# A change to a kernel

A Trainium2 kernel in Tile. Each change is traced through the code before it is run; then its result is given, and at the end why.

## The inputs

From the reference program:

~~~python
kernel_name = 'mk_gps_d4_gnn_r16_1f8160'
~~~

The reference program's inputs, by name, type and shape:

~~~text
x: float32 [3125, 256]
src: int32 [50000]
dst: int32 [50000]
edge_weight: float32 [50000]
L0_gnn_W: float32 [256, 256]
L0_gnn_att_src: float32 [4, 64]
L0_gnn_att_dst: float32 [4, 64]
L0_gnn_bias: float32 [256]
L0_gnn_gamma: float32 [256]
L0_gnn_beta: float32 [256]
L0_mix_w_qkv: float32 [256, 768]
L0_mix_b_qkv: float32 [768]
L0_mix_kln_g: float32 [32]
L0_mix_kln_b: float32 [32]
L0_mix_vln_g: float32 [32]
L0_mix_vln_b: float32 [32]
L0_mix_w1: float32 [256, 256]
L0_mix_b1: float32 [256]
L0_mix_w2: float32 [256, 256]
L0_mix_b2: float32 [256]
L0_ffn_gate_w: float32 [256, 8]
L0_ffn_gate_b: float32 [8]
L0_ffn_W1: float32 [8, 256, 512]
L0_ffn_b1: float32 [8, 512]
L0_ffn_W2: float32 [8, 512, 256]
L0_ffn_b2: float32 [8, 256]
L1_gnn_c1_w1: float32 [256, 256]
L1_gnn_c1_b1: float32 [256]
L1_gnn_c1_w2: float32 [256, 256]
L1_gnn_c1_b2: float32 [256]
L1_gnn_c1_g: float32 [256]
L1_gnn_c1_b: float32 [256]
L1_gnn_bn1_g: float32 [256]
L1_gnn_bn1_b: float32 [256]
L1_gnn_c2_w1: float32 [256, 256]
L1_gnn_c2_b1: float32 [256]
L1_gnn_c2_w2: float32 [256, 256]
L1_gnn_c2_b2: float32 [256]
L1_gnn_c2_g: float32 [256]
L1_gnn_c2_b: float32 [256]
L1_gnn_bn2_g: float32 [256]
L1_gnn_bn2_b: float32 [256]
L1_mix_W_qkv: float32 [256, 384]
L1_mix_W_out: float32 [128, 256]
L1_mix_b_out: float32 [256]
L1_ffn_Wg: float32 [256, 8]
L1_ffn_bg: float32 [8]
L1_ffn_bias: float32 [8]
L1_ffn_W1: float32 [8, 256, 512]
L1_ffn_b1: float32 [8, 512]
L1_ffn_W2: float32 [8, 512, 256]
L1_ffn_b2: float32 [8, 256]
L2_gnn_W: float32 [256, 256]
L2_gnn_att_src: float32 [8, 32]
L2_gnn_att_dst: float32 [8, 32]
L2_gnn_bias: float32 [256]
L2_gnn_gamma: float32 [256]
L2_gnn_beta: float32 [256]
L2_mix_W_qkv: float32 [256, 768]
L2_mix_b_qkv: float32 [768]
L2_mix_W_out: float32 [256, 256]
L2_mix_b_out: float32 [256]
L2_ffn_attention_mask: float32 [8, 1, 1, 256]
L2_ffn_wr: float32 [256, 1]
L2_ffn_br: float32 [1]
L2_ffn_w1: float32 [256, 1024]
L2_ffn_b1: float32 [1024]
L2_ffn_w2: float32 [1024, 256]
L2_ffn_b2: float32 [256]
L3_gnn_W1: float32 [256, 512]
L3_gnn_b1: float32 [512]
L3_gnn_W2: float32 [512, 512]
L3_gnn_b2: float32 [512]
L3_gnn_W3: float32 [512, 256]
L3_gnn_b3: float32 [256]
L3_mix_wq: float32 [256, 256]
L3_mix_wk: float32 [256, 256]
L3_mix_wv: float32 [256, 256]
L3_mix_wo: float32 [256, 256]
L3_mix_bo: float32 [256]
L3_mix_ln_k_g: float32 [64]
L3_mix_ln_k_b: float32 [64]
L3_mix_ln_v_g: float32 [64]
L3_mix_ln_v_b: float32 [64]
L3_ffn_Wr: float32 [256, 8]
L3_ffn_br: float32 [8]
L3_ffn_ln_g: float32 [8, 256]
L3_ffn_ln_b: float32 [8, 256]
L3_ffn_W1: float32 [8, 256, 1024]
L3_ffn_b1: float32 [8, 1024]
L3_ffn_W2: float32 [8, 1024, 256]
L3_ffn_b2: float32 [8, 256]
~~~

## The kernel

This version passes the check below. Parts that the changes do not touch are left out, as marked.

~~~python
import math
from contextlib import ExitStack
import concourse.bass as bass
import concourse.tile as tile
from concourse import bass_isa, mybir
from concourse._compat import with_exitstack
from concourse.masks import make_identity
F32 = mybir.dt.float32
BF16 = mybir.dt.bfloat16
I32 = mybir.dt.int32
AF = mybir.ActivationFunctionType
ALU = mybir.AluOpType
AX = mybir.AxisListType
ET = mybir.EngineType
PSUM = bass.MemoryType.PSUM
DRAM = bass.MemoryType.DRAM
P = 128
N = 3125
D = 256
NB = 25
NP = NB * P
LAST = N - (NB - 1) * P
BB = 5
E = 50000
EP, EC = 125, 400
NC = 391
NS = 416
# ... lines 28 to 33 stand in the diff
QS = NS // 4
SUPER = [(s, min(512, NP - s)) for s in range(0, NP, 512)]
IN_RANGE = "a block is how many of 24 comparisons hold: 0..24"
EXPERT_RANGE = "an expert is how many of 7 comparisons hold: 0..7"
PLACE_RANGE = "an expert's first row, and at most 24 blocks more"
def bc(ap, shape):
    idx, full = [], []
    own = list(ap.shape)
    for n in shape:
        if n is None:
            idx.append(slice(None))
            full.append(own.pop(0))
        else:
            idx.append(None)
            full.append(n)
    assert not own
    return ap[tuple(idx)].to_broadcast(full)
class Net:
    def __init__(self, ctx, tc, a, out):
# ... lines 53 to 55 left out
        self.dram = ctx.enter_context(tc.tile_pool(name="dram", bufs=1, space=DRAM))
        self.ident = c.tile([P, P], F32, name="ident")
        make_identity(nc, self.ident)
        self.cols = c.tile([P, P], F32, name="cols")
        nc.gpsimd.iota(self.cols, pattern=[[1, P]], base=0, channel_multiplier=0,
                       allow_small_or_imprecise_dtypes=True)
        self.row = c.tile([P, 1], F32, name="row")
        nc.gpsimd.iota(self.row, pattern=[[0, 1]], base=0, channel_multiplier=1,
                       allow_small_or_imprecise_dtypes=True)
        self.before = c.tile([P, P], F32, name="before")
        nc.vector.tensor_scalar(self.before, self.cols, self.row, None, op0=ALU.is_lt)
        self.earlier = c.tile([P, P], F32, name="earlier")
        nc.vector.tensor_scalar(self.earlier, self.cols, self.row, None, op0=ALU.is_gt)
        self.real = c.tile([P, 1], F32, name="real")
        nc.vector.tensor_scalar(self.real, self.row, float(LAST), None, op0=ALU.is_lt)
        self.low = c.tile([P, NE, NE], F32, name="low")
        nc.gpsimd.iota(self.low, pattern=[[1, NE], [-1, NE]], base=0, channel_multiplier=0,
                       allow_small_or_imprecise_dtypes=True)
        nc.vector.tensor_scalar(self.low, self.low, 0.0, None, op0=ALU.is_gt)
        self.first = c.tile([P, NE], F32, name="first")
        nc.gpsimd.iota(self.first, pattern=[[NP, NE]], base=1, channel_multiplier=0,
                       allow_small_or_imprecise_dtypes=True)
        self.ones = c.tile([P, P], F32, name="ones")
        nc.vector.memset(self.ones, 1.0)
        self.ones3 = c.tile([3, P], BF16, name="ones3")
# ... lines 81 to 93 stand in the diff
                              a["x"][b * P:(b + BB) * P].rearrange("(t p) f -> p t f", p=P))
    def pool(self, name, bufs, space=None, side=None):
        more = {} if space is None else dict(space=space)
        return self.tc.tile_pool(name=name, bufs=bufs, side=side, reuse_waits="tile", **more)
# ... lines 98 to 111 left out
        self.nc.sync.dma_start(t, bass.AP(tensor=w.tensor, offset=w.offset, ap=[[0, P], [1, n]]))
        return t
    def edges(self):
# ... lines 115 to 119 left out
        self.dl_rows, self.lo_rows, self.hi_rows, self.lo2_rows, self.hi2_rows = (
            self.dram.tile([NS, P], BF16, name=n) for n in ("dl_rows", "lo_rows", "hi_rows", "lo2_rows", "hi2_rows"))
        self.marks = self.rc.tile([QS, 3, 4, P], F32, name="marks")
        self.links = self.rc.tile([NE, 2, NS], F32, name="links")
# ... lines 124 to 130 stand in the diff
            flat = self.a["dst"].rearrange("p c -> (p c)")
            nc.scalar.dma_start(nxt[:EP - 1], flat[1:1 + (EP - 1) * EC].rearrange("(p c) -> p c", c=EC))
# ... lines 133 to 136 left out
            ws = p.tile([EP, EC], F32, name="ws")
# ... lines 138 to 150 left out
            nf = p.tile([EP, EC], F32, name="nf")
# ... lines 152 to 161 left out
            with tc.If(unsorted > 0):
                half = self.dram.tile([E, 4], F32, name="half")
                self.sort_by(rec, P, "low", half)
                with self.pool("again", 1) as ap:
# ... lines 166 to 172 stand in the diff
            at = 4 * (P - 1) + 1
            nc.scalar.dma_start(fl[:, 1, :NC - 1], lv[:NC - 1, at:at + 1].rearrange("c o -> o c"))
            nc.scalar.dma_start(fl[:, 1, NC - 1:], listed[E - 1:E, 1:2])
            fli = p.tile([1, 2, NC], I32, name="fli")
# ... lines 177 to 220 left out
            rows = p.tile([n, 3, 4, P], F32, name="rows")
# ... lines 222 to 246 left out
            for i in range(4):
                nc.tensor.matmul(q[:, i * n:(i + 1) * n], b[:, i:i + 1], self.ident[:n, :n], start=True, stop=True)
            nc.vector.tensor_copy(self.blk, q)
# ... lines 250 to 256 stand in the diff
            after = p.tile([n, 4, P], F32, name="after")
            nc.vector.tensor_scalar(after, dl, float(P), None, op0=ALU.is_ge)
# ... lines 259 to 309 left out
            at = p.tile([P, NB, P], F32, name="at")
# ... lines 311 to 341 left out
            after = p.tile([P, P], F32, name="after")
# ... lines 343 to 355 left out
            at = p.tile([EP, EC], F32, name="at")
# ... lines 357 to 360 left out
                place = p2.tile([EP, EC], F32, name="place")
# ... lines 362 to 392 left out
    def tok(self, q, xT, t, w, cols=slice(None), bias=None):
# ... lines 394 to 422 left out
    def feat(self, q, xT, s, n, w, f0, more=()):
# ... lines 424 to 427 left out
    def norm_group(self, p, ps, b, keep_xn=False, each=None, turn=True):
# ... lines 429 to 439 left out
    def norm_x(self, **how):
        with self.pool("ln", 2) as p, self.pool("ln_ps", 3, PSUM) as ps:
            for b in range(0, NB, BB):
                self.norm_group(p, ps, b, **how)
# ... lines 444 to 456 left out
        at = agg.rearrange("p t w -> p (t w)")[:, bass.ds(self.block_of(t, ET.DVE) * w, w)]
# ... lines 458 to 461 left out
    def gather_sum(self, pool, ps, table, w, agg, weighted=False, steps=None):
# ... lines 463 to 469 left out
                    m = pool.tile([P, n, w], F32, name="msg", bufs=7)
# ... lines 471 to 496 left out
    def source_terms(self, pool, al, H, ase, segm):
        nc, tc = self.nc, self.tc
        kk = 2 if H > 4 else 1
        nh = (NB + kk - 1) // kk
        M = nh * H
        lo, hi = ((self.lo_rows, self.hi_rows), (self.lo2_rows, self.hi2_rows))[kk - 1]
        rows = self.dram.tile([H, NS, P], F32, name=f"terms{H}")
# ... lines 504 to 506 left out
        with self.pool("st", 1) as p, self.pool("st2", 2) as p2, \
# ... lines 508 to 525 left out
            own = p.tile([P, 1], I32, name="own")
# ... lines 527 to 622 left out
            for i in range(4):
                r = p.tile([QS, P, H], F32, name="r", bufs=8 // H)
                for h in range(H):
                    nc.vector.scalar_tensor_tensor(r[:, :, h], later[:, i], ov[:, i, h:h + 1], vals[i][:, h, :],
# ... lines 627 to 633 stand in the diff
        wd = self.a[pre + "W"]
        w = pool.tile([P, 2, D + 2 * H], F32, name=pre + "W")
        nc.sync.dma_start(w[:, :, :D], wd.rearrange("(k p) f -> p k f", p=P))
        att = [self.rows(pool, pre + "att_src"), self.rows(pool, pre + "att_dst")]
        bias, gamma = self.rows(pool, pre + "bias"), self.rows(pool, pre + "gamma")
# ... lines 639 to 645 left out
        agg = pool.tile([P, NB, W], F32, name="agg")
        al = pool.tile([P, 2, NB, H], F32, name="al")
        ase = pool.tile([P, NS, H], F32, name="ase")
# ... lines 649 to 656 left out
        self.source_terms(pool, al[:, 0], H, ase, segm)
        mx = pool.tile([P, NB, H], F32, name="mx")
        for t in range(NB):
            nc.gpsimd.indirect_dma_start(out=mx[:, t, :], out_offset=None, in_=segm,
# ... lines 661 to 681 stand in the diff
        state = {}
        heads = agg[:, :, :D].rearrange("p t (h c) -> p t h c", h=H)
        with ExitStack() as own:
            steps = side(own)
# ... lines 686 to 718 left out
            def fetch(g):
                msg = msgs.tile([P, G, W], F32, name="msg")
                for j in range(G):
                    self.gather(msg[:, j, :D], htab, g * G + j)
                state["msg", g] = msg
            def scale(g):
                msg = state["msg", g]
# ... lines 726 to 732 stand in the diff
            def sums(g):
                oh, msg = state.pop(("oh", g)), state.pop(("msg", g))
# ... lines 735 to 752 left out
            for g in range(ng + 1):
# ... lines 754 to 765 left out
                if g:
# ... lines 767 to 772 stand in the diff
            nc.vector.tensor_copy(deg, agg[:, :, D + H])
        if tiny:
            nc.vector.tensor_scalar(ws, agg[:, :, D:D + H], tiny, None, op0=ALU.add)
            nc.vector.reciprocal(ws, ws)
        else:
            nc.vector.reciprocal(ws, agg[:, :, D:D + H])
# ... lines 779 to 785 stand in the diff
                    for h in range(H):
                        nc.scalar.mul(heads[:, t, h, :], heads[:, t, h, :], ws[:, t, h:h + 1])
            o = agg[:, s, :D]
# ... lines 789 to 810 left out
        nc.vector.tensor_reduce(m, v, axis=AX.X, op=ALU.add)
# ... lines 812 to 822 left out
    def through(self, pool, ps, wT, bd, w, own=False):
# ... lines 824 to 839 left out
    def key_values(self, mw, mp, ps, w, bias, gb, hc, bd, nb=BB):
        nc = self.nc
        ng = 512 // hc
# ... lines 843 to 891 left out
        s3 = sv.rearrange("p k (h c) -> p (k h) c", c=hc)
        nc.vector.tensor_tensor(s3, q[:, :D].rearrange("p (h c) -> p h c", c=hc), gvb, ALU.mult)
        nbv = mw.tile([P, hc], F32, name="nbv")
        nc.vector.tensor_scalar(nbv, bv, float(N), None, op0=ALU.mult)
# ... lines 896 to 908 left out
    def mix0(self, mw, own):
        nc, tc = self.nc, self.tc
        mp = own.enter_context(self.pool("mix2", 2))
        mz = own.enter_context(self.pool("mix1", 1))
        ps = own.enter_context(self.pool("mix_ps", 2, PSUM))
        pre = "L0_mix_"
        w = self.weight(mw, pre + "w_qkv")
        bias = self.row_of_three(mw, pre + "b_kv")
        gb = [self.plain(mw, pre + n) for n in ("kln_g", "kln_b")] + [self.rows(mw, pre + n) for n in ("vln_g", "vln_b")]
        bq, b1 = self.plain(mw, pre + "b_q"), self.plain(mw, pre + "b1")
        w1, w2 = self.weight(mw, pre + "w1"), self.weight(mw, pre + "w2")
        bd = mw.tile([P, 2, P], F32, name="bd")
        def steps():
            self.add_rows(mz, "L0_gnn_beta", "L0_mix_b2")
            wT = self.turned(mz, ps, w, 2, "wT")
            yield from self.key_values(mz, mp, ps, w, bias, gb, 32, bd)
            m = self.through(mz, ps, wT, bd, w1, own=True)
            yield
            q = ps.tile([P, 512], F32, name="mm")
            for j in range(2):
                nc.tensor.matmul(q[:, j:j + 1], bd[:, j, :], bq[:, j:j + 1], start=True, stop=True)
            t = mz.tile([P, 2], F32, name="bqd")
            nc.vector.tensor_copy(t, q[:, :2])
            q = ps.tile([P, 512], F32, name="mm")
            for f in range(2):
                for j in range(2):
                    nc.tensor.matmul(q[:, f:f + 1], w1[:, j, f * P:(f + 1) * P], t[:, j:j + 1],
                                     start=(j == 0), stop=(j == 1))
            nc.vector.tensor_tensor(b1, b1, q[:, :2], ALU.add)
            yield
            for s, n in SUPER:
                h = mp.tile([P, 2, 512], F32, name="h")
                for k in range(2):
                    q = ps.tile([P, 512], F32, name="mm")[:, :n]
                    self.feat(q, self.xT, s, n, m, k * P)
                    nc.scalar.activation(h[:, k, :n], q, AF.Gelu, bias=b1[:, k:k + 1])
                yield
                for i in range(n // P):
                    q = ps.tile([P, 512], F32, name="mm")[:, :D]
                    self.tok(q, h, i, w2)
                    self.add_x(s // P + i, q)
                    yield
        return steps()
    def mix1(self, mw, mp, ps):
        nc = self.nc
        pre = "L1_mix_"
# ... lines 955 to 1000 left out
        ps = own.enter_context(self.pool("mix_ps", 2, PSUM))
        pre = "L2_mix_"
        w, wo = self.weight(mw, pre + "W_qkv"), self.weight(mw, pre + "W_out")
        bias, bq, bv = self.row_of_three(mw, pre + "b_qkv"), self.plain(mw, pre + "b_q"), self.plain(mw, pre + "b_v")
# ... lines 1005 to 1030 left out
                s2 = mp.tile([P, 2], F32, name="s2")
# ... lines 1032 to 1111 left out
        pre = "L3_mix_"
# ... lines 1113 to 1127 left out
    def split3(self, pool, src, n, name):
        nc = self.nc
        f = n // P
        v = pool.tile([P, f], F32, name="spv")
        nc.sync.dma_start(v, src.rearrange("(p f) -> p f", p=P))
        parts = pool.tile([P, 3, f], BF16, name="sp3")
        for k in range(3):
            nc.vector.tensor_copy(parts[:, k, :], v)
            if k < 2:
                nc.vector.tensor_tensor(v, v, parts[:, k, :], ALU.subtract)
# ... lines 1138 to 1150 stand in the diff
        if affine is not None:
            lg, lb = (self.plain(p, pre + n) for n in affine)
        head = whole.enter_context(ExitStack())
# ... lines 1154 to 1170 stand in the diff
                xg = r.tile([P, 2, P], F32, name="xg", bufs=4)
                self.to_T(ps, xn[:, i, :], xg)
# ... lines 1173 to 1200 left out
            at = r.tile([P, BB, 2], F32, name="at")
            last = r.tile([P, BB], F32, name="last")
            nc.vector.tensor_reduce(last, pos, axis=AX.X, op=ALU.max)
            both = r.tile([P, BB], F32, name="both")
# ... lines 1205 to 1212 stand in the diff
            nc.vector.tensor_tensor(c, c, pos, ALU.subtract)
            nc.vector.tensor_reduce(cw[:, b:b + BB, 0], c, axis=AX.X, op=ALU.add)
            for i in range(BB):
                n = LAST if b + i == NB - 1 else P
                for k in range(2):
# ... lines 1218 to 1237 stand in the diff
            nf = r1.tile([P, NE], F32, name="nf")
            nc.vector.tensor_copy(nf, ni)
            zero = r1.tile([P, NE], F32, name="zero")
            nc.vector.memset(zero, 0.0)
# ... lines 1242 to 1257 stand in the diff
            ex = r1.tile([1, ES], F32, name="exf")
            nc.vector.memset(ex, 0.0)
            st0 = r1.tile([1, ES], F32, name="st0")
            nc.vector.memset(st0, 0.0)
            for e in range(1, NE):
                s = st[0:1, e:e + 1]
                nc.vector.scalar_tensor_tensor(ex, sl, s, ex, op0=ALU.is_ge, op1=ALU.add)
                t = r.tile([1, ES], F32, name="stt")
# ... lines 1266 to 1271 stand in the diff
            rows_at = p.tile([1, ES], I32, name="rows_at")
            nc.vector.scalar_tensor_tensor(rows_at, ex, float(NP), sl, op0=ALU.mult, op1=ALU.add)
            head.close()
            lp = whole.enter_context(self.pool("mo2", 1, side="right"))
            b2 = lp.tile([3, NE * D], BF16, name="b2")
            nc.sync.dma_start(b2, b2d)
            with self.pool("sl3", 3) as s3, self.pool("sl2", 2) as s2, \
                    self.pool("pt", 1, PSUM) as pt, \
                    self.pool("ph", 2, PSUM) as ph:
                state = {}
                def load(t):
                    at = nc.values_load(rows_at[0:1, t:t + 1], engines=(ET.SP,), min_val=0,
                                        max_val=NE * NP - P, skip_runtime_bounds_check_because=PLACE_RANGE)
# ... lines 1285 to 1294 stand in the diff
                    xe = s2.tile([P, 2, P], F32, name="xe")
                    if affine is None:
                        nc.vector.tensor_copy(xe, q)
                    else:
# ... lines 1299 to 1328 stand in the diff
                    e = d["e"]
                    q = ph.tile([P, D], F32, name="y")
                    nc.tensor.matmul(q, self.ones3, b2[:, bass.ds(e * D, D)], start=True, stop=False)
# ... lines 1332 to 1359 stand in the diff
        m = pool.tile([P, nb], F32, name="m")
        nc.vector.tensor_reduce(m, lg, axis=AX.X, op=ALU.max)
# ... lines 1362 to 1368 left out
        nc.vector.tensor_reduce(s, e, axis=AX.X, op=ALU.add)
        if guard:
            none = pool.tile([P, nb], F32, name="none")
# ... lines 1372 to 1375 left out
    def top2(self, pool, once, v):
        nc, nb, n = self.nc, v.shape[1], v.shape[2]
        other, own = bc(v, [None, None, n, None]), bc(v, [None, None, None, n])
# ... lines 1379 to 1384 left out
        sel = pool.tile([P, nb, n], F32, name="sel")
        nc.vector.tensor_reduce(sel, gt, axis=AX.X, op=ALU.add)
# ... lines 1387 to 1403 stand in the diff
        mv = pool.tile([P, 2, 2], F32, name=name + "mv")
        for k in range(2):
# ... lines 1406 to 1419 left out
        pre = f"L1_gnn_c{i}_"
        w1, w2 = self.weight(pool, pre + "w1"), self.weight(pool, pre + "w2")
        b1, b2 = self.three_of(pool, pre + "b1"), self.plain(pool, pre + "b2")
        g, be = self.plain(pool, pre + "g"), self.plain(pool, pre + "b")
        tab = self.dram.tile([NP, D], F32, name=pre + "tab")
        agg = pool.tile([P, NB, D], F32, name="agg")
# ... lines 1426 to 1433 left out
        self.gather_sum(pool, ps, tab, D, agg, weighted=True, steps=steps)
# ... lines 1435 to 1456 left out
            hT = gw.tile([P, 2, NP], F32, name="hT")
# ... lines 1458 to 1476 left out
    def ffn(self, *args, **more):
        with ExitStack() as whole:
            route, rest = self.mixture(whole, *args, **more)
            for b in range(0, NB, BB):
# ... lines 1481 to 1487 stand in the diff
        with self.pool("mix", 1) as mw:
            with self.pool("gnn", 1) as gw, self.pool("gnn2", 2) as gp:
                self.gat(Pools(gw, gp, GAT_ONE), "L2_gnn_", 8, 0.0, lambda own: self.mix2(mw, own))
    def ffn2(self):
        nc, tc = self.nc, self.tc
# ... lines 1493 to 1502 stand in the diff
                nc.scalar.copy(xn_all[:, b:b + BB, :], xn)
                for i in range(BB):
# ... lines 1505 to 1514 left out
            ids = p.tile([P, NB], I32, name="ids")
            back = p.tile([P, NB], I32, name="backs")
            cw = p.tile([P, NB], F32, name="cw")
            with self.pool("rk", 1) as r, self.pool("rk2", 2) as r2, \
# ... lines 1519 to 1528 left out
                base = r.tile([P, 1], I32, name="base")
# ... lines 1530 to 1543 left out
                    ge = r2.tile([P, nd, NB], F32, name="ge")
# ... lines 1545 to 1585 left out
                at = r.tile([P, NB], F32, name="at")
# ... lines 1587 to 1589 left out
                nc.gpsimd.iota(node, pattern=[[P, NB]], base=KS * P, channel_multiplier=1,
                               allow_small_or_imprecise_dtypes=True)
                nc.vector.tensor_tensor(place, place, node, ALU.subtract)
                nc.vector.tensor_tensor(place, place, sel, ALU.mult)
                nc.vector.tensor_tensor(place, place, node, ALU.add)
# ... lines 1595 to 1601 stand in the diff
                tc.add_to_no_dep_group(pre, s.ins)
            with self.pool("ks", 1) as k1, self.pool("ks2", 2) as k2, \
                    self.pool("ks_ps", 2, PSUM) as ps:
                xs = k1.tile([P, KS, D], F32, name="xs")
                sT = k1.tile([P, 2, KS * P], F32, name="sT")
# ... lines 1607 to 1613 stand in the diff
                    n = min(4, KS - t0)
                    h = k2.tile([P, 8, 512], F32, name="h")
                    for c in range(8):
                        q = ps.tile([P, 512], F32, name="h")[:, :n * P]
                        self.feat(q, sT, t0 * P, n * P, w1, c * P)
                        nc.scalar.activation(h[:, c, :n * P], q, AF.Gelu_apprx_tanh, bias=b1[:, c:c + 1])
                    y = k2.tile([P, 4, D], F32, name="y")
                    for i in range(n):
# ... lines 1622 to 1633 stand in the diff
    def gcn3(self):
        nc, tc = self.nc, self.tc
        with self.pool("gnn", 1) as gw, self.pool("gnn2", 2) as gp:
# ... lines 1637 to 1643 left out
            agg = gw.tile([P, NB, 512], F32, name="agg")
# ... lines 1645 to 1695 left out
    def layer3(self):
# ... lines 1697 to 1703 stand in the diff
        o = self.out
# ... lines 1705 to 1711 stand in the diff
        self.long, self.short, self.names = long, short, names
    def tile(self, shape, dtype, name, **more):
        long = name in self.names or name.startswith("L")
        return (self.long if long else self.short).tile(shape, dtype, name=name, **more)
@with_exitstack
def tile_gps(ctx: ExitStack, tc: tile.TileContext, a: dict, out: bass.AP):
    net = Net(ctx, tc, a, out)
# ... lines 1719 to 1726 stand in the diff
            net.xT = xp.tile([P, 2, NP], F32, name="xT")
            net.layer3()
    net.xT = None
    net.ffn3()
    net.store()
def laid_out(inputs):
# ... lines 1733 to 1759 left out
    a["L3_mix_wqkv"] = np.concatenate([a.pop("L3_mix_" + n).T for n in ("wq", "wk", "wv")], axis=1)
    a["L3_mix_wo"] = a["L3_mix_wo"].T
# ... lines 1762 to 1767 stand in the diff
def kernel(**inputs):
# ... lines 1769 to 1774 left out
    for name, v in laid_out(inputs).items():
        arrays[f"in_{name}"] = v
        args[name] = nc.dram_tensor(f"in_{name}", v.shape, _mybir.dt.from_np(v.dtype), kind="ExternalInput").ap()
# ... lines 1778 to 1782 left out
~~~

## The check

Each version is built for the chip and then run in the instruction-level simulator with its race detector on. The run must end, and the outputs must be finite and agree with the reference within bounds. A version can fail by a data race, a semaphore race, a deadlock, NaN or inf, wrong values, a read of memory that it has not written, or a refusal by the build. The simulator fills memory that was never written with NaN and refuses most reads of bytes that still belong to an earlier tile. Tile gives a tile its slot at its first write; tiles of one tag take their slots in the order in which the code first writes them, while other ready work may be reordered; a deadlock over slots is found when the kernel is built.

## Change 1, to the kernel above

~~~diff
--- before.py
+++ after.py
@@ -28,6 +28,8 @@
 G = 4
 NE = 8
 ES = 56
+DX = D + 4
+MARK = 32768
 EPS = 1e-5
 FAR = 1e6
 LOW = -1e30
@@ -81,13 +83,11 @@
         nc.vector.memset(self.ones3, 1.0)
         self.eps = c.tile([P, 1], F32, name="eps")
         nc.vector.memset(self.eps, EPS)
-        self.sent = self.dram.tile([NE * NP, D], F32, name="sent")
-        self.back = self.dram.tile([ES * P, D], F32, name="back")
-        with self.pool("zeros", 1) as zp:
-            zeros = zp.tile([P, 8 * D], F32, name="zeros")
-            nc.gpsimd.memset(zeros, 0.0)
-            for r in range(0, NE * NP, 8 * P):
-                nc.scalar.dma_start(self.sent[r:r + 8 * P].rearrange("(p k) f -> p (k f)", p=P), zeros)
+        self.sent = self.dram.tile([NE * NP, DX], F32, name="sent")
+        self.back = self.dram.tile([2 * NP + NE * NP + 32 * P, D], F32, name="back")
+        self.goes = c.tile([P, NB, 2], F32, name="goes")
+        nc.gpsimd.iota(self.goes, pattern=[[P, NB], [NP, 2]], base=0, channel_multiplier=1,
+                       allow_small_or_imprecise_dtypes=True)
         self.x = c.tile([P, NB, D], F32, name="x")
         for b in range(0, NB, BB):
             nc.sync.dma_start(self.x[:, b:b + BB, :],
@@ -124,7 +124,7 @@
         self.last = self.rc.tile([P, NB], I32, name="last")
         self.none = self.rc.tile([P, NB], F32, name="none")
         listed = self.dram.tile([NC * P, 4], F32, name="listed")
-        with self.pool("edge", 1) as p:
+        with self.pool("edge", 1, side="right") as p:
             dst = p.tile([EP, EC], I32, name="dst")
             nc.sync.dma_start(dst, self.a["dst"])
             nxt = p.tile([EP, EC], I32, name="nxt")
@@ -166,7 +166,7 @@
                     rec2 = ap.tile([EP, EC, 4], F32, name="rec2")
                     nc.sync.dma_start(rec2, half.rearrange("(p c) f -> p c f", c=EC))
                     self.sort_by(rec2, NB, "high", listed)
-        with self.pool("slot", 1) as p, self.pool("slot_ps", 1, PSUM) as ps:
+        with self.pool("slot", 1, side="right") as p, self.pool("slot_ps", 1, PSUM) as ps:
             fl = p.tile([1, 2, NC], F32, name="fl")
             lv = listed.rearrange("(c e) f -> c (e f)", e=P)
             nc.sync.dma_start(fl[:, 0, :], lv[:, 1:2].rearrange("c o -> o c"))
@@ -250,7 +250,7 @@
             self.runs(rows[:, 1], b)
     def runs(self, dl, b):
         nc, tc, n = self.nc, self.tc, QS
-        with self.pool("run", 1) as p, self.pool("run_ps", 1, PSUM) as ps:
+        with self.pool("run", 1, side="right") as p, self.pool("run_ps", 1, PSUM) as ps:
             reset, pen, later = (self.marks[:, i] for i in range(3))
             before = p.tile([n, 4, P], F32, name="before")
             nc.vector.tensor_scalar(before, dl, 0.0, None, op0=ALU.is_lt)
@@ -627,7 +627,7 @@
                                                    op0=ALU.add, op1=ALU.max)
                 nc.sync.dma_start(segm[i * QS * P:(i + 1) * QS * P].rearrange("(t e) h -> t (e h)", e=P),
                                   r.rearrange("t e h -> t (e h)"))
-    def gat(self, pool, pre, H, tiny, side, deg=None, after=None):
+    def gat(self, pool, pre, H, tiny, side, deg=None, after=None, during=None):
         nc, tc = self.nc, self.tc
         C = D // H
         W = D + H + (deg is not None)
@@ -661,21 +661,24 @@
                                          in_offset=bass.IndirectOffsetOnAxis(ap=self.last[:, t:t + 1], axis=0))
         nc.vector.tensor_tensor(mx, mx, bc(self.none, [None, None, H]), ALU.add)
         nc.vector.tensor_tensor(mx, mx, al[:, 0], ALU.max)
-        dm = pool.tile([P, NB, 2, H], F32, name="dm")
+        dm3 = pool.tile([P, NB, 2, H, 3], BF16, name="dm3")
+        ws = pool.tile([P, NB, H], F32, name="ws")
+        once = ExitStack()
+        op = once.enter_context(self.pool("once", 1))
+        dm = op.tile([P, NB, 2, H], F32, name="dm")
         nc.vector.tensor_copy(dm[:, :, 0, :], al[:, 1])
         nc.vector.tensor_tensor(mx, mx, al[:, 1], ALU.add)
         nc.vector.scalar_tensor_tensor(dm[:, :, 1, :], mx, 0.2, mx, op0=ALU.mult, op1=ALU.max)
-        dm3 = pool.tile([P, NB, 2, H, 3], BF16, name="dm3")
-        left = pool.tile([P, NB, 2, H], F32, name="left")
+        left = op.tile([P, NB, 2, H], F32, name="left")
         for i in range(3):
             v = left if i else dm
             nc.vector.tensor_copy(dm3[..., i], v)
             if i < 2:
                 nc.vector.tensor_tensor(left, v, dm3[..., i], ALU.subtract)
-        ws = pool.tile([P, NB, H], F32, name="ws")
         nc.vector.tensor_tensor(ws, al[:, 0], al[:, 1], ALU.add)
         nc.vector.scalar_tensor_tensor(ws, ws, 0.2, ws, op0=ALU.mult, op1=ALU.max)
         nc.vector.tensor_tensor(ws, ws, dm[:, :, 1, :], ALU.subtract)
+        once.close()
         dmf = dm3.rearrange("p t s h k -> p (t s h k)")
         Z = 2
         ng = NS // G
@@ -726,7 +729,7 @@
                 al_ = state["w", g // Z][:, (g % Z) * G:(g % Z + 1) * G, :]
                 mh = msg[:, :, :D].rearrange("p j (h c) -> p j h c", h=H)
                 nc.vector.tensor_tensor(mh, mh, bc(al_, [None, None, None, C]), ALU.mult)
-                nc.scalar.copy(msg[:, :, D:D + H], al_)
+                nc.vector.tensor_copy(msg[:, :, D:D + H], al_)
                 if deg is not None:
                     nc.vector.memset(msg[:, :, D + H:], 1.0)
                 state["oh", g] = self.one_hot(pool, g)
@@ -767,6 +770,8 @@
                     self.add_group(agg, g - 1, state.pop(("q", g - 1)))
                 if g % 6:
                     next(steps, None)
+                if g < ng and during is not None:
+                    during(g)
             for _ in steps:
                 pass
         if deg is not None:
@@ -779,7 +784,7 @@
         then = after() if after is not None else None
         for b in range(0, NB, BB):
             s = slice(b, b + BB)
-            if H > 4:
+            if H > 4 or b < 2 * BB:
                 nc.vector.tensor_tensor(heads[:, s], heads[:, s], bc(ws[:, s], [None, None, None, C]), ALU.mult)
             else:
                 for t in range(b, b + BB):
@@ -1138,13 +1143,13 @@
         out = self.dram.tile([3, n], BF16, name=name)
         nc.sync.dma_start(out.rearrange("k (p f) -> p k f", p=P), parts)
         return out
-    def mixture(self, whole, pre, names, kind, gate, gate_b, H, act, twice=False, affine=None):
+    def mixture(self, whole, mark, pre, names, kind, gate, gate_b, H, act, twice=False, affine=None):
         nc, tc, a = self.nc, self.tc, self.a
         w1n, b1n, w2n, b2n = (pre + n for n in names)
         nh, nq = H // P, H // 512
+        mark *= MARK
         p = whole.enter_context(self.pool("mo", 1, side="right"))
         ids = p.tile([P, NB, 2], I32, name="ids")
-        idf = p.tile([P, NB, 2], F32, name="idf")
         cw = p.tile([P, NB, 2], F32, name="cw")
         run = p.tile([P, NE], F32, name="run")
         nc.vector.memset(run, 0.0)
@@ -1154,17 +1159,17 @@
         r1 = head.enter_context(self.pool("ro", 1, side="right"))
         r = head.enter_context(self.pool("ro2", 2, side="right"))
         ps = head.enter_context(self.pool("ro_ps", 2, PSUM))
-        xs = r1.tile([P, NB, D], F32, name="xs")
+        xs = r1.tile([P, NB, DX], F32, name="xs")
+        nc.vector.tensor_copy(xs[:, :, D:D + 2], self.goes)
         wg = self.weight(r1, gate)
         bg = self.rows(r1, gate_b[0])
         for nm in gate_b[1:]:
             nc.vector.tensor_add(bg, bg, self.rows(r1, nm))
-        b1 = self.split3(r, a[b1n].rearrange("e h -> (e h)"), NE * H, pre + "b1_3")
         b2d = self.split3(r, a[b2n].rearrange("e h -> (e h)"), NE * D, pre + "b2_3")
         def route(b):
             mv, rs = self.stats(r, lambda i: self.x[:, b + i, :], BB, "ln")
             q = ps.tile([P, BB, NE], F32, name="lg", bufs=1)
-            rows = xs[:, b:b + BB, :]
+            rows = xs[:, b:b + BB, :D]
             xn = r.tile([P, BB, D], F32, name="xn") if twice else rows
             for i in range(BB):
                 self.normed(xn[:, i, :], self.x[:, b + i, :], mv, rs, i)
@@ -1205,8 +1210,8 @@
             nc.vector.tensor_reduce(both, pos, axis=AX.X, op=ALU.add)
             nc.vector.tensor_tensor(at[:, :, 0], both, last, ALU.subtract)
             nc.vector.tensor_copy(at[:, :, 1], last)
-            nc.vector.tensor_scalar(idf[:, b:b + BB, :], at, -1.0, None, op0=ALU.add)
-            nc.vector.tensor_copy(ids[:, b:b + BB, :], idf[:, b:b + BB, :])
+            nc.vector.tensor_scalar(ids[:, b:b + BB, :], at, -1.0, None, op0=ALU.add)
+            nc.vector.tensor_scalar(xs[:, b:b + BB, D + 2:], at, float(mark), None, op0=ALU.add)
             nc.vector.tensor_tensor(pos, pos, bc(last, [None, None, NE]), ALU.is_equal)
             nc.vector.tensor_tensor(pos, pos, c, ALU.mult)
             nc.vector.tensor_reduce(cw[:, b:b + BB, 1], pos, axis=AX.X, op=ALU.add)
@@ -1218,20 +1223,18 @@
                     s = nc.gpsimd.indirect_dma_start(
                         out=self.sent,
                         out_offset=bass.IndirectOffsetOnAxis(ap=ids[:n, b + i, k:k + 1], axis=0),
-                        in_=rows[:n, i, :], in_offset=None)
+                        in_=xs[:n, b + i, :], in_offset=None)
                     if b + i + k:
                         tc.declare_no_dep(s.ins, group=pre, reason="every row has a place of its own")
                     tc.add_to_no_dep_group(pre, s.ins)
         def rest():
             wp = whole.enter_context(self.pool("ew", 1))
-            w1 = wp.tile([P, NE, 2 * H], F32, name="w1")
             w2 = wp.tile([P, NE, nh * D], F32, name="w2")
             for e in range(NE):
-                nc.sync.dma_start(w1[:, e, :].rearrange("p (k f) -> p k f", k=2),
-                                  a[w1n][e].rearrange("(k p) f -> p k f", p=P))
                 nc.sync.dma_start(w2[:, e, :].rearrange("p (k f) -> p k f", k=nh),
                                   a[w2n][e].rearrange("(k p) f -> p k f", p=P))
-            w1f, w2f = w1.rearrange("p e f -> p (e f)"), w2.rearrange("p e f -> p (e f)")
+            w2f = w2.rearrange("p e f -> p (e f)")
+            w1d = a[w1n].rearrange("e d f -> (e d) f")
             ni = r1.tile([P, NE], I32, name="ni")
             nc.vector.tensor_scalar(ni, run, 127.0, None, op0=ALU.add)
             nc.vector.tensor_scalar(ni, ni, 7, None, op0=ALU.logical_shift_right)
@@ -1242,16 +1245,6 @@
             st = r1.tile([P, NE], F32, name="st")
             nc.vector.tensor_tensor_scan(st, nf, zero, 0.0, ALU.add, ALU.add)
             nc.vector.tensor_sub(st, st, nf)
-            step = r1.tile([P, NE - 1], F32, name="step")
-            nc.vector.tensor_scalar(step, nf[:, :NE - 1], float(P), float(NP), op0=ALU.mult, op1=ALU.subtract)
-            back_at = r1.tile([P, NB, 2], F32, name="back_at")
-            nc.vector.tensor_copy(back_at, idf)
-            for e in range(1, NE):
-                t = r.tile([P, NB, 2], F32, name="ge")
-                nc.vector.tensor_scalar(t, idf, float(e * NP), step[:, e - 1:e], op0=ALU.is_ge, op1=ALU.mult)
-                nc.vector.tensor_tensor(back_at, back_at, t, ALU.add)
-            backi = p.tile([P, NB, 2], I32, name="backi")
-            nc.vector.tensor_copy(backi, back_at)
             sl = r1.tile([1, ES], F32, name="sl")
             nc.gpsimd.iota(sl, pattern=[[1, ES]], base=0, channel_multiplier=0,
                            allow_small_or_imprecise_dtypes=True)
@@ -1266,6 +1259,14 @@
                 nc.vector.tensor_scalar(t, sl, s, s, op0=ALU.is_ge, op1=ALU.mult)
                 nc.vector.tensor_tensor(st0, st0, t, ALU.max)
             nc.vector.tensor_sub(sl, sl, st0)
+            place = r1.tile([1, ES], F32, name="place")
+            nc.vector.tensor_scalar(place, sl, float(P), None, op0=ALU.mult)
+            nc.vector.scalar_tensor_tensor(place, ex, float(NP), place, op0=ALU.mult, op1=ALU.add)
+            q = ps.tile([P, ES], F32, name="own", bufs=1)
+            nc.tensor.matmul(q, self.ones[0:1, :], place, start=True, stop=True)
+            own, void = (p.tile([P, ES], F32, name=n) for n in ("own", "void"))
+            nc.vector.tensor_scalar(own, q, self.row, float(1 + mark), op0=ALU.add, op1=ALU.add)
+            nc.vector.tensor_scalar(void, q, self.row, float(2 * NP), op0=ALU.add, op1=ALU.add)
             nc.vector.tensor_scalar(sl, sl, float(NB - 1), float(P), op0=ALU.min, op1=ALU.mult)
             exi = p.tile([1, ES], I32, name="exi")
             nc.vector.tensor_copy(exi, ex)
@@ -1285,10 +1286,12 @@
                     more = (ET.DVE,) if affine is not None else ()
                     e = nc.values_load(exi[0:1, t:t + 1], engines=(ET.PE, ET.SP) + more, min_val=0,
                                        max_val=NE - 1, skip_runtime_bounds_check_because=EXPERT_RANGE)
-                    xr = s3.tile([P, D], F32, name="xr")
+                    xr = s3.tile([P, DX], F32, name="xr", bufs=5)
                     nc.sync.dma_start(xr, self.sent[bass.ds(at, P), :])
-                    br = s3.tile([3, H], BF16, name="br")
-                    nc.sync.dma_start(br, b1[:, bass.ds(e * H, H)])
+                    w1 = s3.tile([P, 2, H], F32, name="w1", bufs=4)
+                    nc.sync.dma_start(w1, w1d[bass.ds(e * D, D), :].rearrange("(k p) f -> p k f", p=P))
+                    br = s3.tile([P, nh], F32, name="br", bufs=4)
+                    nc.sync.dma_start(br, a[b1n][bass.ds(e * P, P), :])
                     q = pt.tile([P, 2, P], F32, name="tx")
                     for k in range(2):
                         nc.tensor.transpose(q[:, k, :], xr[:, k * P:(k + 1) * P], self.ident)
@@ -1299,30 +1302,26 @@
                         for k in range(2):
                             nc.vector.tensor_scalar(xe[:, k, :], q[:, k, :], lg[:, bass.ds(e * 2 + k, 1)],
                                                     lb[:, bass.ds(e * 2 + k, 1)], op0=ALU.mult, op1=ALU.add)
-                    state[t] = dict(e=e, br=br, xe=xe)
+                    o, v = own[:, t:t + 1], void[:, t:t + 1]
+                    to = s3.tile([P, 2], F32, name="to")
+                    nc.vector.tensor_scalar(to, xr[:, D:D + 2], v, None, op0=ALU.subtract)
+                    nc.vector.scalar_tensor_tensor(to, xr[:, D + 2:], o, to, op0=ALU.is_equal, op1=ALU.mult)
+                    toi = s3.tile([P, 1], I32, name="toi", bufs=5)
+                    nc.vector.scalar_tensor_tensor(toi, to[:, 0:1], v, to[:, 1:2], op0=ALU.add, op1=ALU.add)
+                    state[t] = dict(e=e, w1=w1, br=br, xe=xe, to=toi)
                 def first(t):
                     d = state[t]
-                    e = d["e"]
-                    h = s2.tile([P, H], F32, name="h")
+                    hT = s2.tile([P, nh, P], F32, name="hT", bufs=3)
                     for j in range(nq):
-                        q = ph.tile([P, 512], F32, name="h")
-                        nc.tensor.matmul(q, self.ones3, d["br"][:, j * 512:(j + 1) * 512], start=True, stop=False)
-                        for k in range(2):
-                            nc.tensor.matmul(q, d["xe"][:, k, :], w1f[:, bass.ds(e * (2 * H) + (k * H + j * 512), 512)],
-                                             start=False, stop=(k == 1))
-                        nc.scalar.activation(h[:, j * 512:(j + 1) * 512], q, act)
-                    d["h"] = h
-                def turn(t):
-                    d = state[t]
-                    hT = s2.tile([P, nh, P], F32, name="hT")
-                    for j in range(nq):
-                        q = ph.tile([P, 4, P], F32, name="th")
-                        for c in range(4):
-                            nc.tensor.transpose(q[:, c, :], d["h"][:, (4 * j + c) * P:(4 * j + c + 1) * P], self.ident)
-                        if j % 2:
-                            nc.scalar.copy(hT[:, 4 * j:4 * j + 4, :], q)
-                        else:
-                            nc.vector.tensor_copy(hT[:, 4 * j:4 * j + 4, :], q)
+                        q = ph.tile([P, 4, P], F32, name="h", bufs=3)
+                        for i in range(4):
+                            c = 4 * j + i
+                            for k in range(2):
+                                nc.tensor.matmul(q[:, i, :], d["w1"][:, k, c * P:(c + 1) * P],
+                                                 d["xe"][:, k, :], start=(k == 0), stop=(k == 1))
+                        for i in range(4):
+                            c = 4 * j + i
+                            nc.scalar.activation(hT[:, c, :], q[:, i, :], act, bias=d["br"][:, c:c + 1])
                     d["hT"] = hT
                 def second(t):
                     d = state.pop(t)
@@ -1332,28 +1331,36 @@
                     for c in range(nh):
                         nc.tensor.matmul(q, d["hT"][:, c, :], w2f[:, bass.ds(e * (nh * D) + c * D, D)],
                                          start=False, stop=(c == nh - 1))
-                    y = s2.tile([P, D], F32, name="y")
+                    y = s2.tile([P, D], F32, name="y", bufs=3)
                     nc.vector.tensor_copy(y, q)
-                    nc.sync.dma_start(self.back[t * P:(t + 1) * P, :], y)
-                for t in range(ES + 3):
+                    s = nc.gpsimd.indirect_dma_start(
+                        out=self.back, out_offset=bass.IndirectOffsetOnAxis(ap=d["to"][:, 0:1], axis=0),
+                        in_=y, in_offset=None)
+                    if t:
+                        tc.declare_no_dep(s.ins, group=pre + "y", reason="every place has a row of its own")
+                    tc.add_to_no_dep_group(pre + "y", s.ins)
+                for t in range(ES + 2):
                     if t < ES:
                         load(t)
                     if 0 <= t - 1 < ES:
                         first(t - 1)
                     if 0 <= t - 2 < ES:
-                        turn(t - 2)
-                    if 0 <= t - 3 < ES:
-                        second(t - 3)
-            with self.pool("co", 8, side="right") as g:
-                for t in range(NB):
-                    n = LAST if t == NB - 1 else P
-                    for k in range(2):
-                        y = g.tile([P, D], F32, name="yb")
-                        nc.gpsimd.indirect_dma_start(
-                            out=y[:n], out_offset=None, in_=self.back,
-                            in_offset=bass.IndirectOffsetOnAxis(ap=backi[:n, t, k:k + 1], axis=0))
-                        nc.vector.scalar_tensor_tensor(self.x[:n, t, :], y[:n], cw[:n, t, k:k + 1], self.x[:n, t, :],
-                                                       op0=ALU.mult, op1=ALU.add)
+                        second(t - 2)
+            back = self.back[:2 * NP].rearrange("(k t p) f -> p t k f", k=2, p=P)
+            with self.pool("co", 3) as g:
+                for b in range(0, NB, BB):
+                    y = g.tile([P, BB, 2, D], F32, name="yb")
+                    whole_ones = BB if b + BB < NB else BB - 1
+                    for k, eng in ((0, nc.sync), (1, nc.scalar)):
+                        eng.dma_start(y[:, :whole_ones, k, :], back[:, b:b + whole_ones, k, :])
+                        if whole_ones < BB:
+                            eng.dma_start(y[:LAST, BB - 1, k, :], back[:LAST, NB - 1, k, :])
+                    for i in range(BB):
+                        t = b + i
+                        n = LAST if t == NB - 1 else P
+                        for k in range(2):
+                            nc.vector.scalar_tensor_tensor(self.x[:n, t, :], y[:n, i, k, :], cw[:n, t, k:k + 1],
+                                                           self.x[:n, t, :], op0=ALU.mult, op1=ALU.add)
         return route, rest
     def exps(self, pool, lg):
         nc, nb, n = self.nc, lg.shape[1], lg.shape[2]
@@ -1387,17 +1394,24 @@
         nc.vector.tensor_scalar(sel, sel, 2.0, None, op0=ALU.is_lt)
         return sel
     def layer0(self):
-        self.norm_x(keep_xn=True)
         with ExitStack() as whole:
             rest = []
             def after():
-                route, r = self.mixture(whole, "L0_ffn_", ("W1", "b1", "W2", "b2"), "plain", "L0_ffn_gate_w",
+                route, r = self.mixture(whole, 0, "L0_ffn_", ("W1", "b1", "W2", "b2"), "plain", "L0_ffn_gate_w",
                                         ["L0_ffn_gate_b"], 512, AF.Gelu)
                 rest.append(r)
                 return route
             with self.pool("mix", 1) as mw, self.pool("gnn", 1) as gw, self.pool("gnn2", 2) as gp:
-                self.gat(Pools(gw, gp, GAT_ONE), "L0_gnn_", 4, 1e-16, lambda own: self.mix0(mw, own), deg=self.deg,
-                         after=after)
+                pool = Pools(gw, gp, GAT_ONE)
+                zeros = pool.tile([P, DX], F32, name="zeros")
+                self.nc.vector.memset(zeros, 0.0)
+                def empty(g):
+                    if g % 4 == 0 and g // 4 < NB:
+                        r = g // 4 * 8 * P
+                        self.nc.sync.dma_start(self.sent[r:r + 8 * P].rearrange("(p k) f -> p k f", p=P),
+                                               bc(zeros, [None, 8, None]))
+                self.gat(pool, "L0_gnn_", 4, 1e-16, lambda own: self.mix0(mw, own), deg=self.deg, after=after,
+                         during=empty)
             rest[0]()
     def batch_norm(self, pool, h, g, b, name):
         nc = self.nc
@@ -1481,7 +1495,7 @@
                 route(b)
             rest()
     def ffn1(self):
-        self.ffn("L1_ffn_", ("W1", "b1", "W2", "b2"), "chosen", "L1_ffn_Wg", ["L1_ffn_bg", "L1_ffn_bias"], 512, AF.Relu)
+        self.ffn(1, "L1_ffn_", ("W1", "b1", "W2", "b2"), "chosen", "L1_ffn_Wg", ["L1_ffn_bg", "L1_ffn_bias"], 512, AF.Relu)
     def layer2(self):
         nc, tc = self.nc, self.tc
         self.norm_x()
@@ -1493,10 +1507,15 @@
         keep = N // 2 - 1
         KS = -(-keep // P)
         pre = "L2_ffn_"
+        done = self.dram.tile([KS * P, D], F32, name="done")
+        kept = self.dram.tile([(KS + NB) * P, D], F32, name="kept")
         with self.pool("kept", 1) as p:
             w1, w2 = self.weight(p, pre + "w1"), self.weight(p, pre + "w2")
             b1, b2 = self.plain(p, pre + "b1"), self.three_of(p, pre + "b2")
             xn_all = p.tile([P, NB, D], F32, name="xn_all")
+            none = p.tile([P, D], F32, name="none")
+            nc.vector.memset(none, 0.0)
+            nc.sync.dma_start(kept[(KS - 1) * P:KS * P], none)
             wt = p.tile([P, NB], F32, name="wt")
             wr, br = self.rows(p, pre + "wr"), self.rows(p, pre + "br")
             def each(lp, ps, b, xn):
@@ -1595,7 +1614,7 @@
                 nc.vector.tensor_copy(ids, place)
             for t in range(NB):
                 s = nc.gpsimd.indirect_dma_start(
-                    out=self.sent, out_offset=bass.IndirectOffsetOnAxis(ap=ids[:, t:t + 1], axis=0),
+                    out=kept, out_offset=bass.IndirectOffsetOnAxis(ap=ids[:, t:t + 1], axis=0),
                     in_=xn_all[:, t, :], in_offset=None)
                 if t:
                     tc.declare_no_dep(s.ins, group=pre, reason="every row has a place of its own")
@@ -1607,7 +1626,7 @@
                 for t0 in range(0, KS, 4):
                     n = min(4, KS - t0)
                     nc.sync.dma_start(xs[:, t0:t0 + n, :],
-                                      self.sent[t0 * P:(t0 + n) * P].rearrange("(t p) f -> p t f", p=P))
+                                      kept[t0 * P:(t0 + n) * P].rearrange("(t p) f -> p t f", p=P))
                     for t in range(t0, t0 + n):
                         self.to_T(ps, xs[:, t, :], sT[:, :, t * P:(t + 1) * P])
                 for t0 in range(0, KS, 4):
@@ -1622,12 +1641,12 @@
                         q = ps.tile([P, D], F32, name="y")
                         self.tok(q, h, i, w2, bias=b2)
                         nc.vector.tensor_copy(y[:, i, :], q)
-                    nc.sync.dma_start(self.back[t0 * P:(t0 + n) * P].rearrange("(t p) f -> p t f", p=P), y[:, :n, :])
+                    nc.sync.dma_start(done[t0 * P:(t0 + n) * P].rearrange("(t p) f -> p t f", p=P), y[:, :n, :])
             with self.pool("co", 8) as g:
                 for t in range(NB):
                     y = g.tile([P, D], F32, name="yb")
                     nc.gpsimd.indirect_dma_start(
-                        out=y, out_offset=None, in_=self.back,
+                        out=y, out_offset=None, in_=done,
                         in_offset=bass.IndirectOffsetOnAxis(ap=back[:, t:t + 1], axis=0))
                     nc.vector.scalar_tensor_tensor(self.x[:, t, :], y, cw[:, t:t + 1], self.x[:, t, :],
                                                    op0=ALU.mult, op1=ALU.add)
@@ -1697,7 +1716,7 @@
         nc, tc = self.nc, self.tc
         self.gcn3()
     def ffn3(self):
-        self.ffn("L3_ffn_", ("W1", "b1", "W2", "b2"), "again", "L3_ffn_Wr", ["L3_ffn_br"], 1024, AF.Gelu, twice=True,
+        self.ffn(2, "L3_ffn_", ("W1", "b1", "W2", "b2"), "again", "L3_ffn_Wr", ["L3_ffn_br"], 1024, AF.Gelu, twice=True,
                  affine=("ln_g", "ln_b"))
     def store(self):
         nc = self.nc
@@ -1705,7 +1724,7 @@
         for b in range(0, NB - 1, 6):
             nc.sync.dma_start(o[b * P:(b + 6) * P].rearrange("(t p) f -> p t f", p=P), self.x[:, b:b + 6, :])
         nc.sync.dma_start(o[(NB - 1) * P:N], self.x[:LAST, NB - 1, :])
-GAT_ONE = ("agg", "al", "mx", "ase", "dm", "dm3", "left", "ws")
+GAT_ONE = ("agg", "al", "mx", "ase", "dm3", "ws", "zeros")
 CONV_ONE = ("agg",)
 class Pools:
     def __init__(self, long, short, names):
@@ -1719,8 +1738,9 @@
     net.deg = net.c.tile([P, NB], F32, name="deg")
     with net.pool("edges", 1) as net.ec:
         with net.pool("runs", 1) as net.rc, net.pool("xT", 1) as xp:
+            net.xT = xp.tile([P, 2, NP], F32, name="xT")
+            net.norm_x(keep_xn=True)
             net.edges()
-            net.xT = xp.tile([P, 2, NP], F32, name="xT")
             for f in (net.layer0, net.layer1, net.ffn1, net.layer2, net.ffn2):
                 f()
         with net.pool("xT", 1) as xp:
@@ -1762,6 +1782,9 @@
     for n in ("br", "b2"):
         a["L2_ffn_" + n] = a["L2_ffn_" + n].reshape(1, -1)
     a["L2_ffn_wr"] = a["L2_ffn_wr"].reshape(1, D)
+    for l in (0, 1, 3):
+        b = a[f"L{l}_ffn_b1"]
+        a[f"L{l}_ffn_b1"] = b.reshape(NE, -1, P).transpose(0, 2, 1).reshape(NE * P, -1)
     for n in ("L2_ffn_b1", "L3_ffn_ln_g", "L3_ffn_ln_b"):
         a[n] = parts(a[n])
     return {n: np.ascontiguousarray(v) for n, v in a.items()}
~~~

### Trace

1. Hunks in order.
 - Constants DX=260 and MARK=32768.
 - `sent` widens to [25600, 260], `back` grows to [36096, 256], the constructor's zero fill goes, `goes` arrives.
 - Pools "edge", "slot" and "run" move to the right side.
 - `gat`: `during`, a short pool "once" for `dm` and `left`, a copy moved from ScalarE to VectorE, VectorE scaling for b < 10.
 - `mixture`: mark, four extra columns in `xs`, scatter of `xs` rows, streamed `w1`, bias as a column, `own`/`void`, transposed first product, scatter into `back`, dense read in "co".
 - `layer0`: zero fill through `empty`; `ffn2`: private `kept` and `done`; `tile_gps`: xT and `norm_x` before `edges`; `laid_out`: b1 transposed per expert.

2. Zero fill. Does it cover `sent` before the first scatter? `empty(g)` fires for g%4==0 and g//4<25. ng = 416/4 = 104, so g=0 gives r=0, g=48 gives r=12288, g=96 gives r=24576, ending at 25600; g=100 gives 25 and is skipped. Source `bc(zeros, [None, 8, None])` is [128,8,260], as is the destination. `route` comes from `after()`, below the loop, and its scatters name all of `sent`. `declare_no_dep` names only the group of scatters, and the zero DMAs are not in it, so that order remains. All 25600 rows hold finite data.

3. Row tags. `goes[p,t,k]` = 128t+p+3200k, copied into columns 256:258; columns 258:260 get `at + mark`, where `at` is the 1-based place (`first` has base 1). Both are written before the scatter of `xs[:n, b + i, :]`. `rows` is now `:D`, so the normalised values stay in 0..255. `ids` takes `at - 1` directly, an integer value converted on write.

4. Can a stale row be taken for a live one? Layer marks are 0, 32768, 65536; `at` is at most 25600. `own` = place+row+1+mark. In ffn1 own is at least 32769, above every layer-0 tag; in ffn3 it is at least 65537, above every ffn1 tag (58368). Zero rows carry 0, and own is at least 1. All below 2^24, so fp32 holds them. A live row carries both places, of two experts, and only one equals own.

5. Where does an unmatched row go? `to` becomes 0 and `toi` = v = place+row+6400. `place` uses `sl` before its clamp to 24, so trailing slots of expert 7 stay distinct: at worst 7*3200+55*128 = 29440, plus 127 plus 6400 = 35967, under 36096. A matched row gives (goes−v)+v = goes, under 6400. Void and real rows cannot meet. For slot 0 of expert 0, row 5: own=6, v=6405; a match for node 300, k=0 gives 300. A trailing slot reads the clamped block, whose tags differ from its unclamped own. Closed.

6. Operands of that code. The broadcast matmul contracts one partition: `ones[0:1, :]` [1,128] with `place` [1,56] gives q [128,56], one bank. `own` and `void` each take one PSUM tensor input; `self.row` is a pointer scalar beside an immediate. The ops in `load` read SBUF only and write `toi` int32. The scatter is issued from GpSimd, which the Trainium skill names as the engine for indirect DMA.

7. First product. `w1d[bass.ds(e * D, D), :]` as "(k p) f" fills [P,2,H]; e is loaded for PE and SP, and the DMA is on SP. The largest slice ends at 2048. lhsT is w1's 128 columns and rhs is xe [d, token], so q[:, i, :] is [hidden, token]. Could one group's start clear another in the bank? Each pair k=0,1 closes before the next i starts. The Trainium skill's PSUM page says first_mm clears bits over the bank, not data, so finished quarters stand. Bias: row e*128+p, column c of the new layout is b1[e, c*128+p], which is hidden unit c*128+p. hT is already the lhsT that `second` needs.

8. Slots. xe has two: load(t) reuses the one read by first(t−2), issued one trip earlier. w1 and br (4) span load and first; toi (5) spans load(t) to second(t) two trips on; hT (3) spans two stages. For t=0, t=30 and t=55 (drained at trip 57) no tile waits on a later first write of its own tag. Banks: tx 1, h 3, y 2, making 6 of 8, after `head.close()`.

9. Combine. Is every row of `back` read also written? Nodes under 3125 are sent for both k, so rows k*3200+node are written. The last batch reads four full tiles and `[:LAST]` of the fifth; LAST=53 and 3072+53=3125. Rows 3125..3199 are never read. The scatters exclude each other only; the dense read is outside that group and waits for each. The next layer's scatters keep their order against these reads.

10. "co" holds 3 × 10240 B = 30720 B, where the closed s3/s2 held at least four w1 tiles and more: at H=512, 16384+5200+hT 6144+y 3072+xe 2048 = 32848 B. The peak does not rise there. Resident w1 (32 or 64 KiB) is gone.

11. ffn2. keep=1561, KS=13. `kept` has 4864 rows; the largest unselected place is 1664+3199=4863. Rows 1561..1663 lie inside the zeroed 1536..1663, written ahead of the scatters by tracked order. `done` is written in rows 0..1663. The lines that set the gather index `back` are left out, so its limit against 1664 rows is not printed.

12. `gat`. dm and left have their last printed reads before `once.close()`: dm feeds ws, left feeds dm3; dm3 and ws live in the long pool. The removed idf, backi and step have no printed reader left.

13. Order at the start. `norm_x` uses x, xT and constants, set earlier; `edges` uses none of xT. Edge pools sit on the right and close before the mixture opens its right pools. The SBUF total with xT (25600 B) live during `edges` cannot be formed from the printed lines; nor can ro_ps with its extra "own" bank.

14. No printed step yields a fault. The riskiest new access is the scatter into `back` followed by the dense read; the unique-place arithmetic of step 5 and tracking outside the group close it. What remains open is space and the unprinted gather index. The forecast is a pass.

Verdict before the run: it passes the check (chance of passing: 81 in 100).

### Result

The version passed the check. It also gave the right result on a Trainium2 chip.

## Why change 1 passed

A near version produced NaN or inf:

~~~text
NonfiniteError: kept_42049 has 26368 nan elements, 80.46875%
~~~

From that version to this one:

~~~diff
--- before.py
+++ after.py
@@ -1514,4 +1514,7 @@
             b1, b2 = self.plain(p, pre + "b1"), self.three_of(p, pre + "b2")
             xn_all = p.tile([P, NB, D], F32, name="xn_all")
+            none = p.tile([P, D], F32, name="none")
+            nc.vector.memset(none, 0.0)
+            nc.sync.dma_start(kept[(KS - 1) * P:KS * P], none)
             wt = p.tile([P, NB], F32, name="wt")
             wr, br = self.rows(p, pre + "wr"), self.rows(p, pre + "br")
~~~

The easiest place to break was `ffn2`, where the change trades the shared `self.sent` for a private `kept`. With `keep = N // 2 - 1` = 1561 and `KS` = 13, the load reads `kept` rows 0 to 1663. The scatter writes the selected rows at places below 1561 and moves the others to `base=KS * P` = 1664 onward. So rows 1561 to 1663, 103 of them, get no scattered data.

The near version lacks only `none`, its memset and `nc.sync.dma_start(kept[(KS - 1) * P:KS * P], none)`. Its message fits exactly: 103 × 256 = 26368 elements, and 26368 of 128 × 256 = 32768 is 80.46875%, the unwritten part of rows 1536 to 1663. The rule comes from the stated check: memory never written holds NaN.

The added DMA zeroes all 128 rows of that block. It stands before the scatters and outside their no-dependency group, so Tile keeps it ahead of them, and the selected rows 1536 to 1560 overwrite zeros. Before change 1 the same gap was harmless because the constructor filled all of `self.sent` with zeros and later writers left finite rows. What unwritten DRAM would do on a chip in the near version is not run.

The trace in hindsight. The forecast was right. Step 11 decided it: it set rows 1561 to 1663 inside the zeroed 1536 to 1663 and kept that write ahead of the scatters. Its numbers recount: 13 tiles, 4864 rows, largest place 4863. Step 14 named the scatter into `back` as the riskiest access, while the near version shows that the padding of `kept` broke there. The pass settles step 13's open space totals and, for this test's inputs, step 11's gather index, which rested on left-out lines. Steps 12 and 13 spoke partly from printed reads only; the pass fits them.

To carry over. When a scatter and a dense read move from a shared, zero-filled buffer to a private one, count the rows that the dense read covers and the scatter leaves, here 1664 against 1561, and find the line that writes the rest first.
